# A change to a kernel

A Trainium2 kernel in raw Bass. Each change is traced through the code before it is run; then its result is given, and at the end why.

## The inputs

From the reference program:

~~~python
kernel_name = 'mk_xattn_ffn_d4_seqx_r8_94c0ba'
~~~

The reference program's inputs, by name, type and shape:

~~~text
x: float32 [32, 64, 128]
ctx_1024: float32 [32, 64, 128]
L0_xattn_ln1_g: float32 [128]
L0_xattn_ln1_b: float32 [128]
L0_xattn_ln2_g: float32 [128]
L0_xattn_ln2_b: float32 [128]
L0_xattn_Wq: float32 [128, 1024]
L0_xattn_Wkv: float32 [128, 2048]
L0_xattn_Wo: float32 [1024, 128]
L0_ffn_ln_gamma: float32 [128]
L0_ffn_ln_beta: float32 [128]
L0_ffn_fc1_q: int32 [128, 512]
L0_ffn_fc1_scales: float32 [1, 512]
L0_ffn_fc1_bias: float32 [512]
L0_ffn_fc2_q: int32 [512, 128]
L0_ffn_fc2_scales: float32 [4, 128]
L0_ffn_fc2_bias: float32 [128]
L1_xattn_Wq: float32 [128, 128]
L1_xattn_bq: float32 [128]
L1_xattn_Wk: float32 [128, 128]
L1_xattn_bk: float32 [128]
L1_xattn_Wv: float32 [128, 128]
L1_xattn_bv: float32 [128]
L1_xattn_Wo: float32 [128, 128]
L1_xattn_bo: float32 [128]
L1_ffn_w_r1: float32 [128, 32]
L1_ffn_b_r1: float32 [32]
L1_ffn_w_r2: float32 [32, 8]
L1_ffn_b_r2: float32 [8]
L1_ffn_w_h1: float32 [128, 32]
L1_ffn_b_h1: float32 [32]
L1_ffn_w_h2: float32 [32, 1]
L1_ffn_b_h2: float32 [1]
L1_ffn_expert_w1: float32 [8, 256, 64]
L1_ffn_expert_b1: float32 [8, 64]
L1_ffn_expert_w2: float32 [8, 64, 384]
L1_ffn_expert_b2: float32 [8, 384]
L1_ffn_w_s1: float32 [256, 64]
L1_ffn_b_s1: float32 [64]
L1_ffn_w_s2: float32 [64, 384]
L1_ffn_b_s2: float32 [384]
L1_ffn_shared_weight: float32 []
L1_ffn_w_f1: float32 [128, 256]
L1_ffn_b_f1: float32 [256]
L1_ffn_w_f2: float32 [256, 128]
L1_ffn_b_f2: float32 [128]
L1_ffn_integration_weight: float32 [128]
L1_ffn_mu: float32 [128]
L2_xattn_Wq: float32 [128, 128]
L2_xattn_bq: float32 [128]
L2_xattn_Wk: float32 [128, 128]
L2_xattn_bk: float32 [128]
L2_xattn_Wv: float32 [128, 128]
L2_xattn_bv: float32 [128]
L2_xattn_Wo: float32 [128, 128]
L2_xattn_bo: float32 [128]
L2_ffn_W_in: float32 [128, 512]
L2_ffn_b_in: float32 [512]
L2_ffn_W_out: float32 [512, 128]
L2_ffn_b_out: float32 [128]
L3_xattn_Wq: float32 [128, 128]
L3_xattn_bq: float32 [128]
L3_xattn_Wk: float32 [128, 128]
L3_xattn_bk: float32 [128]
L3_xattn_Wv: float32 [128, 128]
L3_xattn_bv: float32 [128]
L3_xattn_Wo: float32 [128, 128]
L3_xattn_bo: float32 [128]
L3_ffn_gate_w: float32 [8, 128]
L3_ffn_weight: float32 [8, 128, 128]
~~~

## The kernel

This version passes the check below. Parts that the changes do not touch are left out, as marked.

~~~python
from contextlib import ExitStack
import numpy as np
import concourse.bass as bass
from concourse import mybir
F32 = mybir.dt.float32
BF16 = mybir.dt.bfloat16
I32 = mybir.dt.int32
U32 = mybir.dt.uint32
ALU = mybir.AluOpType
ACT = mybir.ActivationFunctionType
AX = mybir.AxisListType
B, S, D = 32, 64, 128
P = 128
TILES = B * S // P
# ... lines 15 to 27 left out
class At:
    def __init__(self, n, pair=None):
        self.n, self.pair = n, pair
    def __sub__(self, k):
        return At(self.n - k, self.pair)
    def times(self, a, b=0):
        v = a * self.n + b
        return v if self.pair is None else self.pair * (2 * a) + v
    def valid(self, tiles):
        return 0 <= self.n < tiles
class Banks:
    def __init__(self):
        self.count = [0] * BANKS
    def plan(self, order, tiles, last):
        fills = Fills({job: b if isinstance(b, tuple) else (b, b) for job, b, _ in order})
        for step in range(tiles + last):
            for job, _, lag in order:
                if 0 <= step - lag < tiles:
                    k = fills.banks[job][(step - lag) % 2]
                    fills.at[job, step - lag] = self.count[k]
                    self.count[k] += 1
        fills.per_pair = [sum((b[0] == k) + (b[1] == k) for b in fills.banks.values()) for k in range(BANKS)]
        return fills
    def plan_chunks(self, jobs, place, before, body, after, pairs):
        fills = Fills({})
        for (job, parity), k in place.items():
# ... lines 54 to 60 left out
        fills.per_pair = [sum(place[job, n % 2] == k for x, n in body for job in jobs.get(x, [])) for k in range(BANKS)]
        return fills
class Fills:
    def __init__(self, banks):
        self.at, self.banks, self.per_pair = {}, banks, None
    def bank(self, job, t):
        return self.banks[job][t.n % 2]
    def before(self, job, t, more=0):
        v = self.at[job, t.n] + more
        return v if t.pair is None else t.pair * self.per_pair[self.bank(job, t)] + v
def run_steps(engine, tiles, last, body):
    lead = last + last % 2
    for n in range(lead):
        body(At(n))
    if tiles > lead:
        with engine.Fori(0, (tiles - lead) // 2) as pair:
            body(At(lead, pair))
            body(At(lead + 1, pair))
    for n in range(max(tiles, lead), tiles + last):
        body(At(n))
# ... lines 81 to 93 left out
ROWS, NROWS = pack([("f0_b2", D), ("a1_bo", D), ("a2_bo", D), ("a3_bo", D), ("f2_bo", D),
# ... lines 95 to 103 left out
def build(nc, A, out, stop=99):
    banks = Banks()
    ctx = ExitStack()
    with ctx:
# ... lines 108 to 110 left out
        def sem(name):
            if name not in sems:
                sems[name] = ctx.enter_context(nc.semaphore(name))
            return sems[name]
# ... lines 115 to 119 left out
        rows = sb("rows", [P, NROWS])
# ... lines 121 to 138 left out
        def mat(table, at, name):
            s, n = at[name]
            return table[:, s:s + n]
# ... lines 142 to 158 left out
        NORMS = 5
# ... lines 160 to 163 left out
        yln = sb("yln", [P, 2, NORMS, D])
# ... lines 165 to 179 left out
        full = [sem(f"bank_full{k}") for k in range(BANKS)]
        free = [sem(f"bank_free{k}") for k in range(BANKS)]
        def fill(pe, plan, job, t):
            pe.wait_ge(free[plan.bank(job, t)], plan.before(job, t, 1))
        def filled(eng, plan, job, t):
            eng.wait_ge(full[plan.bank(job, t)], plan.before(job, t, 1))
        def stored(eng, plan, job, t):
            eng.wait_ge(free[plan.bank(job, t)], plan.before(job, t, 2))
        pe_parts, act_parts, dve_parts, pool_parts, sp_parts = [], [], [], [], []
# ... lines 189 to 194 left out
        loaded = {name: sem(f"loaded_{name}") for name, _, _ in LOADS + LATER}
        def have(eng, *names):
            for n in names:
                eng.wait_ge(loaded[n], 16)
# ... lines 199 to 207 left out
        setup_plan = banks.plan([(f"A{c}", c, 0) for c in range(4)] + [(f"B{c}", 4 + c, 0) for c in range(4)], 1, 0)
        consts_ready = sem("consts_ready")
        bqs_ready = sem("bqs_ready")
        f0w_ready = sem("f0w_ready")
        f0_int = sem("f0_int")
        f1_derived_ready = sem("f1_derived_ready")
        sw_tanh = sem("sw_tanh")
        derived_step = sem("derived_step")
        zeroed = sem("zeroed")
        loaded_be2 = sem("loaded_be2")
# ... lines 218 to 225 left out
        def pe_setup(pe):
            have(pe, "w0")
            for c in range(4):
                fill(pe, setup_plan, f"A{c}", T0)
                for j in range(4):
                    h = 8 * (c // 2) + 2 * j + c % 2
                    p = 64 * (h % 2)
                    m = nc.tensor.matmul(ps(c, D, j * D), mat(w0, W0, "q")[p:p + 64, (h // 2) * D:(h // 2 + 1) * D],
                                         mat(w0, W0, "k")[p:p + 64, (h // 2) * D:(h // 2 + 1) * D], start=True, stop=True)
                m.then_inc(full[c], 1)
            for c in range(4):
                fill(pe, setup_plan, f"B{c}", T0)
                for j in range(4):
                    h = 8 * (c // 2) + 2 * j + c % 2
                    p = 64 * (h % 2)
                    m = nc.tensor.matmul(ps(4 + c, D, j * D), mat(w0, W0, "v")[p:p + 64, (h // 2) * D:(h // 2 + 1) * D],
                                         mat(w0, W0, "o")[p:p + 64, (h // 2) * D:(h // 2 + 1) * D], start=True, stop=True)
# ... lines 243 to 252 left out
        def dve_setup(dve):
            have(dve, "const")
            nc.vector.tensor_copy(identb[:, :], ident)
            nc.vector.tensor_copy(m1b[:, :], mat(const, CONST, "m1"))
            for n in range(2):
                m = nc.vector.tensor_copy(m23b[:, n, :].rearrange("p (h k) -> p h k", k=S),
                                          mat(const, CONST, f"m{n + 2}").unsqueeze(1).to_broadcast((P, 8, S)))
            m.then_inc(consts_ready, 1)
            nc.vector.tensor_copy(selb[:, :, :], mat(const, CONST, "sel")[0:96, :])
# ... lines 262 to 264 left out
            have(dve, "w0q", "rows")
            nc.vector.tensor_copy(f0w1[:, :], w0q[:, 0, :]).then_inc(f0_int, 1)
            nc.vector.tensor_copy(f0w2[:, :, :], w0q[:, 1, :]).then_inc(f0_int, 1)
            nc.vector.tensor_scalar(f0hb[:, :], mat(rows, ROWS, "f0_b2"), 0.5, None, ALU.mult).then_inc(f0_int, 1)
            dve.wait_ge(f0_int, 2)
            nc.vector.scalar_tensor_tensor(out=f0w1[:, :], in0=f0w1[:, :], scalar=-128.0, in1=mat(rows, ROWS, "f0_s1"),
                                           op0=ALU.add, op1=ALU.mult).then_inc(f0w_ready, 1)
            nc.vector.tensor_scalar(f0w2[:, :, :], f0w2[:, :, :], -128.0, 0.5, ALU.add, ALU.mult).then_inc(f0_int, 1)
            dve.wait_ge(f0_int, 4)
            nc.vector.tensor_tensor(f0w2[:, :, :].rearrange("p c d -> p (c d)"), f0w2[:, :, :].rearrange("p c d -> p (c d)"),
                                    mat(rows, ROWS, "f0_s2"), ALU.mult).then_inc(f0w_ready, 1)
        def dve_setup2(dve):
# ... lines 277 to 287 left out
            nc.vector.tensor_scalar(dv("omsw"), dv("tanh"), -0.5, 0.5, ALU.mult, ALU.add)
            nc.vector.tensor_scalar(dv("sw"), dv("tanh"), 0.5, 0.5, ALU.mult, ALU.add).then_inc(f1_derived_ready, 1)
# ... lines 290 to 298 left out
        pe_parts.append(pe_setup)
        act_parts.append(act_setup)
        dve_parts.append(dve_setup)
        dve_parts.append(dve_setup2)
        pool_parts.append(pool_setup)
        class Norm:
            def __init__(self, name, i):
                self.i, self.tiles = i, 0
                self.stats_done, self.var_done, self.eps_added, self.rstd_done, self.y_ready = (
                    sem(f"{name}_{x}") for x in ("stats", "var", "eps", "rstd", "y"))
            def take(self):
                self.tiles += TILES
                return self.tiles - TILES
            def stats(self, dve, src, t, base):
                u, n = t.n % 2, t.times(1, base + 1)
                carry(dve, "dve")
                nc.vector.bn_stats(st[:, u, self.i, :], src).then_inc(self.stats_done, 1)
                dve.wait_ge(self.stats_done, n)
                carry(dve, "dve")
                nc.vector.bn_aggr(mv[:, u, self.i, :], st[:, u, self.i, :]).then_inc(self.var_done, 1)
            def root(self, pool, t, base):
                u, n = t.n % 2, t.times(1, base + 1)
                pool.wait_ge(self.var_done, n)
                pool.tensor_tensor(ve[:, u, self.i:self.i + 1], mv[:, u, self.i, 1:2], epsv[:, 0:1], ALU.add) \
                    .then_inc(self.eps_added, 1)
                pool.wait_ge(self.eps_added, n)
                pool.tensor_tensor(rstd[:, u, self.i:self.i + 1], ve[:, u, self.i:self.i + 1], epsv[:, 1:2], ALU.pow) \
                    .then_inc(self.rstd_done, 1)
            def apply(self, dve, src, t, base):
                u, n = t.n % 2, t.times(1, base + 1)
                dve.wait_ge(self.rstd_done, n)
                nc.vector.tensor_scalar(yln[:, u, self.i, :], src, mv[:, u, self.i, 0:1], rstd[:, u, self.i:self.i + 1],
                                        ALU.subtract, ALU.mult).then_inc(self.y_ready, 1)
        def carry(eng, name):
            eng.sem_inc(sem(f"{name}_carried"), 1)
        normA = Norm("norm", 0)
        normB = Norm("norm2", 1)
# ... lines 336 to 363 stand in the diff
                    nc.vector.scalar_tensor_tensor(out=xt(t), in0=ps(k, P), scalar=scale, in1=xt(t),
                                                   op0=ALU.mult, op1=ALU.add).then_inc(free[k], 1)
                if stats:
# ... lines 367 to 412 stand in the diff
                else:
# ... lines 414 to 426 stand in the diff
                         ("t0a", 7, 3), ("t0b", 4, 3), ("u0a", 5, 3), ("u0b", 6, 3),
                         ("t1a", 7, 3), ("t1b", 4, 3), ("u1a", 5, 3), ("u1b", 6, 3)], TILES, 6)
        tail_a0 = Tail(a0, ["y", f0hb[:, :]], double=True, affine="f0", ready=sem("a0_lnT_ready"))
        used["n"] = 0
# ... lines 431 to 440 left out
        a0_max = sem("a0_max")
        a0_rsum = sem("a0_rsum")
        a0_probs = sem("a0_probs")
        def a0_pe(pe, step):
            t = step - 3
            if t.valid(TILES):
                u = t.n % 2
                for b in range(2):
                    for half in range(2):
                        job = f"s{b}{'ab'[half]}"
                        fill(pe, a0, job, t)
# ... lines 452 to 460 left out
            if t.valid(TILES):
                u = t.n % 2
                fill(pe, a0, "out", t)
# ... lines 464 to 469 left out
            if t.valid(TILES):
                u = t.n % 2
                stored(pe, a0, "lat", t)
                for c in range(4):
                    fill(pe, a0, f"q{c}", t)
# ... lines 475 to 478 left out
                fill(pe, a0, "key", t)
# ... lines 480 to 483 left out
            if t.valid(TILES):
                u = t.n % 2
                fill(pe, a0, "lat", t)
                pe.wait_ge(normC.y_ready, t.times(1, 1))
                nc.tensor.transpose(ps(a0.bank("lat", t), P), yln[:, u, normC.i, :], ident)
                pe.wait_ge(norm02.y_ready, t.times(1, 1))
                nc.tensor.transpose(ps(a0.bank("lat", t), P, P), yln[:, u, norm02.i, :], ident).then_inc(full[a0.bank("lat", t)], 1)
            t = step - 6
            if t.valid(TILES):
                tail_a0.turn(pe, t)
            t = step - 3
            if t.valid(TILES):
                u = t.n % 2
                for b in range(2):
                    for half in range(2):
                        job = f"t{b}{'ab'[half]}"
                        fill(pe, a0, job, t)
# ... lines 501 to 506 left out
                    for half in range(2):
                        job = f"u{b}{'ab'[half]}"
                        fill(pe, a0, job, t)
# ... lines 510 to 512 left out
        def a0_act(act, step):
            t = step - 3
            if t.valid(TILES):
                for b in range(2):
# ... lines 517 to 519 left out
                    for half in range(2):
                        k = a0.bank(f"s{b}{'ab'[half]}", t)
                        for j in range(4):
                            g = 4 * half + j
                            m = nc.scalar.activation(e0[:, b, g, :], ps(k, P, j * P), ACT.Exp, bias=negmax0[:, b, g:g + 1],
# ... lines 525 to 532 left out
            if t.valid(TILES):
                u, k = t.n % 2, a0.bank("lat", t)
                filled(act, a0, "lat", t)
                nc.scalar.activation(kvT[:, u, :, 0:S], ps(k, P).rearrange("p (b k) -> p b k", b=2), ACT.Identity,
                                     bias=vec("ln1_b"), scale=vec("ln1_g"))
                nc.scalar.activation(kvT[:, u, :, S:P], ps(k, P, P).rearrange("p (b k) -> p b k", b=2), ACT.Identity,
                                     bias=vec("ln2_b"), scale=vec("ln2_g")).then_inc(free[k], 1)
            t = step - 6
            if t.valid(TILES):
                tail_a0.store(act, t)
# ... lines 543 to 704 left out
        a1_ctile, a1_max, a1_exp, a1_rsum, a1_probs = (
            sem(f"a1_{x}") for x in ("ctile", "max", "exp", "rsum", "probs"))
# ... lines 707 to 752 left out
        def a1_act(act, step):
# ... lines 754 to 760 left out
            if t.valid(TILES):
# ... lines 762 to 766 left out
                nc.scalar.activation(qk1[:, u, 1, :], ps(k, P, P), ACT.Identity, bias=vec("a1_bk")).then_inc(free[k], 1)
# ... lines 768 to 775 left out
        def a1_dve(dve, step):
# ... lines 777 to 782 left out
            if t.valid(TILES):
                u, k = t.n % 2, a1.bank("att", t)
                filled(dve, a1, "att", t)
                nc.vector.scalar_tensor_tensor(out=y1[:, u, :], in0=ps(k, P), scalar=vec("a1_bv"), in1=cols(lnT, t),
                                               op0=ALU.add, op1=ALU.add).then_inc(free[k], 1)
# ... lines 788 to 823 left out
        ALPHA, BETA, GATE = range(3)
        def parts(it):
            return (BETA, GATE) if it == 0 else (ALPHA, BETA, GATE)
        def turn(new, it, old, it_old):
            return ([(x, new) for x in (("R", "H0", "L", "O", "W") if it == 0 else ("H1",))] + [(f"D{it_old}", old), (f"M{it}", new)]
                    + [(f"E{it_old}", old), (f"Ca{it}", new), (f"Cb{it}", new)] + [(f"F{it_old}", old), (f"G{it_old}", old)]
                    + [(f"Cc{it}", new)])
# ... lines 831 to 882 left out
        def s1(name):
            return [sem(f"f1_{name}{n}") for n in range(2)]
# ... lines 885 to 888 left out
        f1_chain = sem("f1_chain")
# ... lines 890 to 893 left out
        def tiles_ready(eng, tail, t):
            eng.wait_ge(free[tail.plan.banks["lnt"][0]], t.times(TC, tail.plan.at["lnt", 0] + TC + 1))
        def w1(name, a=0, b=None, rows_=P):
            s0, n = W1F[name]
# ... lines 898 to 990 left out
        def f1_act(act, x, t):
            n = t.n % 2
            it = int(x[-1]) if x[-1].isdigit() else 0
            def take(job):
                filled(act, f1, job, t)
                return f1.bank(job, t)
            if x == "R":
                k = take("r1")
                nc.scalar.activation(f1_bb[0:32, n, 1, :], psum[0:32, k, :], ACT.Gelu, bias=vec("b_r1")[0:32, :]).then_inc(free[k], 1)
# ... lines 1000 to 1012 left out
            if x[0] == "H":
                for c in range(EC):
                    k = take(f"h{it}{c}")
                    nc.scalar.activation(f1_H[:, n, c, :], ps(k), ACT.Gelu, bias=vec("b_e1", c)).then_inc(free[k], 1)
                k = take(f"hs{it}")
                nc.scalar.activation(f1_Hs[0:HE, n, :], psum[0:HE, k, :], ACT.Gelu, bias=vec("b_s1")[0:HE, :]).then_inc(free[k], 1)
            if x[0] == "C":
                for s, p in controls(x):
# ... lines 1021 to 1024 left out
                    else:
                        o = f1_tg[:, n, i, :] if p == GATE else f1_ta[n][:, i, :]
                        bias = (dv("hbg") if p == GATE else dv("hba")) if s == "s" else 0.0
                        m = nc.scalar.activation(o, ps(k), ACT.Tanh, bias=bias, scale=0.5)
                    m.then_inc(free[k], 1)
            if x[0] == "D":
# ... lines 1031 to 1034 left out
                nc.scalar.activation(f1_lb[:, n, :, :], f1_lb[:, n, :, :], ACT.Ln, bias=1.0).then_inc(f1_log[n], 1)
                act.preload_act_table(ACT.Gelu)
            if x[0] == "F":
                k = take(f"hh{it}")
                nc.scalar.activation(f1_bb[0:32, n, 0, :], psum[0:32, k, :], ACT.Gelu, bias=vec("b_h1")[0:32, :]).then_inc(free[k], 1)
                for j in range(2):
                    k = take(f"f1{it}{j}")
                    nc.scalar.activation(f1_bb[:, n, 1 + j, :], ps(k), ACT.Gelu, bias=vec("b_f1", j)).then_inc(free[k], 1)
            if x[0] == "G":
                k = take(f"ha{it}")
                if it == 0:
                    act.wait_ge(f1_v[n], f1n(t, 1, 1))
                nc.scalar.activation(f1_lb[:, n, 0, :], ps(k), ACT.Tanh, bias=dv("hbh2"), scale=0.5).then_inc(free[k], 1)
        def f1_dve(dve, x, t, chain):
            n = t.n % 2
            it = int(x[-1]) if x[-1].isdigit() else 0
            def link(m):
                chain[0] += 1
                m.then_inc(f1_chain, 1)
                dve.wait_ge(f1_chain, chain[0] if t.pair is None else t.pair * CHAIN + chain[0])
            if x == "L":
                k = f1.bank("lg", t)
                filled(dve, f1, "lg", t)
                b_r2 = mat(rows, ROWS, "b_r2").unsqueeze(1).to_broadcast((P, TC, E))
                nc.vector.tensor_tensor(f1_lg[:, n, :, :], ps(k, TC * E).rearrange("p (i e) -> p i e", i=TC), b_r2, ALU.add) \
# ... lines 1060 to 1070 left out
                iota = mat(const, CONST, "iota").unsqueeze(1).unsqueeze(1).to_broadcast((P, TC, 3, E))
# ... lines 1072 to 1076 left out
                for s, sign in ((0, -0.5), (1, 0.5)):
                    nc.vector.tensor_scalar(f1_w[:, n, :, s], f1_th[:, n, :], sign, 0.5, ALU.mult, ALU.add).then_inc(f1_weights[n], 1)
# ... lines 1079 to 1086 left out
            if x[:2] == "Ca":
# ... lines 1088 to 1091 left out
                nc.vector.tensor_scalar(f1_N[n], f1_X[:, n, :], -1.0, vec("mu"), ALU.mult, ALU.add).then_inc(f1_err[n], 1)
# ... lines 1093 to 1095 left out
            if x[0] == "E":
# ... lines 1097 to 1099 left out
                if it:
                    v = f1_V[:, n, :].unsqueeze(1).to_broadcast((P, 3, C1))
                    link(nc.vector.scalar_tensor_tensor(out=f1_ta[n], in0=f1_ta[n], scalar=1.0, in1=v, op0=ALU.add, op1=ALU.mult))
# ... lines 1103 to 1105 left out
                if it:
                    link(nc.vector.scalar_tensor_tensor(out=f1_lb[:, n, :, :], in0=f1_ta[n], scalar=0.5, in1=f1_lb[:, n, :, :],
                                                        op0=ALU.mult, op1=ALU.add))
                link(nc.vector.tensor_tensor(f1_lb[:, n, :, :], f1_lb[:, n, :, :], f1_cw[:, n, :, :], ALU.mult))
                link(nc.vector.scalar_tensor_tensor(out=f1_tg[:, n, :, :], in0=f1_tg[:, n, :, :], scalar=1.0, in1=f1_lb[:, n, :, :],
                                                    op0=ALU.add, op1=ALU.mult))
                link(nc.vector.tensor_tensor(f1_tg[:, n, 0, :], f1_tg[:, n, 0, :], f1_tg[:, n, 1, :], ALU.add))
                link(nc.vector.tensor_tensor(f1_tg[:, n, 0, :], f1_tg[:, n, 0, :], f1_tg[:, n, 2, :], ALU.add))
                nc.vector.scalar_tensor_tensor(out=f1_N[n], in0=f1_tg[:, n, 0, :], scalar=0.05, in1=f1_X[:, n, :],
                                               op0=ALU.mult, op1=ALU.add).then_inc(f1_xnext[n], 1)
                if it == 0:
                    link(nc.vector.tensor_tensor(f1_V[:, n, :], f1_lb[:, n, 0, :], f1_lb[:, n, 1, :], ALU.add))
                    nc.vector.tensor_tensor(f1_V[:, n, :], f1_V[:, n, :], f1_lb[:, n, 2, :], ALU.add).then_inc(f1_v[n], 1)
            if x[0] == "G":
# ... lines 1120 to 1123 left out
                nc.vector.tensor_scalar(f1_lb[:, n, 1, :], ps(k), vec("b_f2"), dv("hiw"), ALU.add, ALU.mult).then_inc(free[k], 1)
                stored(dve, f1, f"f2{it}", t)
                stored(dve, f1, f"ha{it}", t)
                link(nc.vector.scalar_tensor_tensor(out=f1_lb[:, n, 1, :], in0=f1_lb[:, n, 0, :], scalar=1.0, in1=f1_lb[:, n, 1, :],
                                                    op0=ALU.add, op1=ALU.mult))
                nc.vector.tensor_tensor(f1_X[:, n, :], f1_X[:, n, :], f1_lb[:, n, 1, :], ALU.add).then_inc(f1_x[n], 1)
            if x == "Z":
                k = f1.bank("xo", t)
                filled(dve, f1, "xo", t)
                nc.vector.tensor_tensor(cols(x_tok, t, C1), cols(x_tok, t, C1), ps(k), ALU.add).then_inc(free[k], 1)
# ... lines 1134 to 1146 left out
        def f1_run(engine, stage):
# ... lines 1148 to 1150 left out
            start = chain[0]
            with engine.Fori(0, PAIRS - 1) as pair:
                for x, n in BODY:
                    stage(x, At(n, pair), chain)
            assert chain[0] - start in (0, CHAIN), chain
# ... lines 1156 to 1175 stand in the diff
            for n in range(2):
                nc.vector.tensor_scalar(f1_cw[:, n, 0, :], f1_cw[:, n, 0, :], 0.0, dv("sw"), ALU.mult, ALU.add)
        def f1_pe_first(pe):
            have(pe, "w1f")
            pe.wait_ge(f1_derived_ready, 2)
        pe_parts.append(f1_pe_first)
        pe_parts.append(lambda e: f1_run(e, lambda x, t, c: f1_pe(e, x, t)))
        act_parts.append(lambda e: e.wait_ge(f1_derived_ready, 1))
        act_parts.append(lambda e: e.preload_act_table(ACT.Gelu))
        act_parts.append(lambda e: f1_run(e, lambda x, t, c: f1_act(e, x, t)))
# ... lines 1186 to 1195 stand in the diff
        def sp_load_later(sp):
            f1_over(sp)
            for name, dst, src in LATER:
                sp.dma_start(dst, src).then_inc(loaded[name], 16)
        sp_parts.append(sp_load_later)
# ... lines 1201 to 1207 left out
        e2 = carve(2 * 2 * PAIR2 * S).rearrange("p (u b g k) -> p u b g k", u=2, b=2, g=PAIR2)
        pT2 = carve(2 * 4 * P).rearrange("p (b j q) -> p b j q", b=2, j=4)
        o2 = carve(2 * 2 * D).rearrange("p (u b d) -> p u b d", u=2, b=2)
        oT2 = carve(P)
        max2 = carve(2 * PAIR2).rearrange("p (b g) -> p b g", b=2)
# ... lines 1213 to 1225 stand in the diff
                    for b in range(2):
                        k = a.bank(f"s{b}", t)
                        fill(pe, a, f"s{b}", t)
                        nc.tensor.matmul(ps(k), identb[:, :], m23b[:, n - 2, :], start=True, stop=False)
                        if b == 0:
# ... lines 1231 to 1236 left out
                if t.valid(TILES):
                    k = a.bank("av", t)
                    fill(pe, a, "av", t)
                    stored(pe, a, "vt", t)
# ... lines 1241 to 1247 left out
                if t.valid(TILES):
                    k = a.bank("vt", t)
                    fill(pe, a, "vt", t)
# ... lines 1251 to 1254 left out
                if t.valid(TILES):
                    k = a.bank("out", t)
                    fill(pe, a, "out", t)
                    stored(pe, a, "cb", t)
                    nc.tensor.matmul(ps(k, D), oT2, wgt(n, "o"), start=True, stop=True).then_inc(full[k], 1)
                t = step - 5
                if t.valid(TILES):
                    k = a.bank("cb", t)
                    fill(pe, a, "cb", t)
                    pe.wait_ge(scaled, t.times(1, 1))
                    for b in range(2):
                        m = nc.tensor.matmul(ps(k, S, b * S), o2[:, t.n % 2, b, :], mat(const, CONST, "two"), start=True, stop=True)
                    m.then_inc(full[k], 1)
                t = step
                if t.valid(TILES):
                    k = a.bank("qkv", t)
                    if t.n == 0:
                        have(pe, "cT")
                    fill(pe, a, "qkv", t)
                    nc.tensor.matmul(ps(k, P, P), wgt(n, "k"), cols(cT, t), start=True, stop=True)
                    nc.tensor.matmul(ps(k, P, 2 * P), wgt(n, "v"), cols(cT, t), start=True, stop=True)
                    lnT_of(pe, before, t)
                    nc.tensor.matmul(ps(k, P), wgt(n, "q"), cols(lnT, t), start=True, stop=True).then_inc(full[k], 1)
                t = step - 3
                if t.valid(TILES):
                    for b in range(2):
                        k = a.bank(f"t{b}", t)
                        fill(pe, a, f"t{b}", t)
                        pe.wait_ge(exped, t.times(2, b + 1))
                        for j in range(4):
                            m = nc.tensor.transpose(ps(k, P, j * P), e2[:, t.n % 2, b, 2 * j:2 * j + 2, :].rearrange("p g k -> p (g k)"), ident)
                        m.then_inc(full[k], 1)
# ... lines 1287 to 1293 stand in the diff
                        stored(act, a, f"s{b}", t)
                        nc.scalar.activation(e2[:, t.n % 2, b, :, :], e2[:, t.n % 2, b, :, :], ACT.Exp).then_inc(exped, 1)
                t = step - 2
                if t.valid(TILES):
                    k = a.bank("vt", t)
                    filled(act, a, "vt", t)
                    if t.n == 0:
                        act.wait_ge(cleared, 1)
                    for r in range(2):
                        rows_ = slice(r * S, (r + 1) * S)
                        m = nc.scalar.activation(Vx[rows_, t.n % 2, :, :].rearrange("p b (j c) -> p b j c", c=32)[:, :, :, r * 16:(r + 1) * 16],
                                                  ps(k, 2 * D)[rows_, :].rearrange("p (b j c) -> p b j c", b=2, c=32)[:, :, :, r * 16:(r + 1) * 16], ACT.Copy)
                    m.then_inc(free[k], 1)
                t = step - 5
                if t.valid(TILES):
                    k = a.bank("cb", t)
                    filled(act, a, "cb", t)
                    nc.scalar.activation(oT2, ps(k, P), ACT.Copy).then_inc(free[k], 1)
                t = step
                if t.valid(TILES):
                    u, k = t.n % 2, a.bank("qkv", t)
                    filled(act, a, "qkv", t)
                    nc.scalar.activation(q2[:, u, :], ps(k, P), ACT.Identity, bias=bqs[:, n - 1:n], scale=DH2 ** -0.5)
                    nc.scalar.activation(kT2[:, u, :], ps(k, P, P), ACT.Identity, bias=vec(f"a{n}_bk"))
                    nc.scalar.activation(vT2[:, u, :, :, :],
                                         ps(k, P, 2 * P).rearrange("p (b k) -> p b k", b=2).unsqueeze(2).to_broadcast((P, 2, 2, S)),
                                         ACT.Identity, bias=vec(f"a{n}_bv")).then_inc(free[k], 1)
                t = step - 3
                if t.valid(TILES):
                    for b in range(2):
                        k = a.bank(f"t{b}", t)
                        filled(act, a, f"t{b}", t)
                        nc.scalar.activation(pT2[:, b, :, :], ps(k), ACT.Copy).then_inc(free[k], 1)
# ... lines 1327 to 1333 stand in the diff
                        k = a.bank(f"s{b}", t)
                        filled(dve, a, f"s{b}", t)
                        nc.vector.tensor_reduce(max2[:, b, :], ps(k).rearrange("p (g k) -> p g k", g=PAIR2), AX.X, ALU.max).then_inc(maxed, 1)
                t = step - 2
# ... lines 1338 to 1345 left out
                if t.valid(TILES):
                    tail.add(dve, t, stats=False)
                t = step - 3
                if t.valid(TILES):
                    dve.wait_ge(exped, t.times(2, 2))
                    nc.vector.tensor_reduce(sum2, e2[:, t.n % 2, :, :, :], AX.X, ALU.add).then_inc(summed, 1)
                t = step - 6
                if t.valid(TILES):
                    tail.stats(dve, t)
                t = step - 4
                if t.valid(TILES):
                    k = a.bank("av", t)
                    filled(dve, a, "av", t)
# ... lines 1359 to 1367 left out
                t = step - 4
                if t.valid(TILES):
                    stored(dve, a, "av", t)
                    dve.sem_inc(scaled, 1)
# ... lines 1372 to 1384 stand in the diff
                t = step
                if t.valid(TILES):
                    u = t.n % 2
                    stored(pool, a, "qkv", t)
                    if t.n >= 2:
                        filled(pool, a, "s1", t - 2)
                    pool.tensor_tensor(qm[:, u, :, :, :], q2[:, u, :].rearrange("p (b q) -> p b q", b=2).unsqueeze(2).to_broadcast((P, 2, H2, S)),
                                       mat(const, CONST, "head").unsqueeze(1).unsqueeze(3).to_broadcast((P, 2, H2, S)), ALU.mult) \
                        .then_inc(spread, 1)
# ... lines 1394 to 1412 stand in the diff
        hq2 = carve(2 * FC * P).rearrange("p (u c t) -> p u c t", u=2, c=FC)
        hr2 = carve(2 * FC * P).rearrange("p (u c t) -> p u c t", u=2, c=FC)
        win2 = carve(F0)
        win2t = carve(F0).rearrange("p (c k) -> p c k", c=FC)
# ... lines 1417 to 1421 left out
        def sm(name, i=0, n=None):
            s0, w = small[name]
            return small2[:, s0 + i:s0 + (w if n is None else i + n)]
        f2s = banks.plan([("xmax", 1, 0), ("xall", 2, 0), ("wt", 0, 0)], 1, 0)
        f2h = banks.plan([(f"h{i}{c}", 4 * (i % 2) + c, 0) for i in range(CHUNKS) for c in range(FC)]
                         + [("hmax", 0, 0), ("hall", 1, 0)], 1, 0)
        f2 = banks.plan([("out", (2, 3), 1), ("lnt", 7, 2)], TILES, 2)
        tail_f2 = Tail(f2, [mat(rows, ROWS, "a3_bo")])
        f2_step = sem("f2_step")
        f2_wt, f2_xmax, f2_xtop, f2_xq, f2_gelu, f2_wout, f2_hmax, f2_htop, f2_hscale, f2_rounded, f2_hq = (
            sem(f"f2_{x}") for x in ("wt", "xmax", "xtop", "xq", "gelu", "wout", "hmax", "htop", "hscale", "rounded", "hq"))
        ones_row = mat(const, CONST, "selw")[0:1, 0:P]
        def f2_dve_first(dve):
# ... lines 1435 to 1454 left out
            for name, w, inv, scale in (("in", win2t, "win_inv", "win_scale"), ("out", wout2, "wout_inv", "wout_scale")):
                raw = mat(w2f, W2F, name).rearrange("p (c k) -> p c k", c=FC)
# ... lines 1457 to 1462 left out
                link(nc.vector.tensor_scalar(w, w, MAGIC, None, ALU.add))
# ... lines 1464 to 1469 left out
            stored(dve, tail_a2.plan, "lnt", At(TILES - 1))
# ... lines 1471 to 1473 left out
            for i in range(CHUNKS):
                x = lnT[:, i * C1:(i + 1) * C1]
                link(nc.vector.tensor_scalar(x, x, sm("x_scale"), MAGIC, ALU.mult, ALU.add))
# ... lines 1477 to 1488 left out
        def f2_pe_first(pe):
            def all_largest(name, plan, own, top, job, job_all):
                pe.wait_ge(own, 1)
                fill(pe, plan, job, T0)
                nc.tensor.transpose(psum[0:1, plan.bank(job, T0), 0:P], sm(name), ident).then_inc(full[plan.bank(job, T0)], 1)
                pe.wait_ge(top, 1)
                fill(pe, plan, job_all, T0)
# ... lines 1496 to 1499 left out
            fill(pe, f2s, "wt", T0)
# ... lines 1501 to 1504 left out
            for i in range(CHUNKS):
                pe.wait_ge(f2_xq, i + 1)
                for c in range(FC):
                    k = f2h.bank(f"h{i}{c}", T0)
                    fill(pe, f2h, f"h{i}{c}", T0)
                    nc.tensor.matmul(ps(k), win2[:, c * P:(c + 1) * P], lnT[:, i * C1:(i + 1) * C1], start=True, stop=True).then_inc(full[k], 1)
            all_largest("h_max", f2h, f2_hmax, f2_htop, "hmax", "hall")
        def f2_act_first(act):
# ... lines 1513 to 1516 left out
            for i in range(CHUNKS):
                for c in range(FC):
                    k = f2h.bank(f"h{i}{c}", T0)
                    filled(act, f2h, f"h{i}{c}", T0)
                    nc.scalar.activation(hid2[:, c, i * C1:(i + 1) * C1], ps(k), ACT.Gelu, bias=vec("f2_bin", c), scale=sm("gelu", c, 1)) \
                        .then_inc(free[k], 1)
            act.wait_ge(f2_hscale, 1)
        def f2_pe(pe, step):
            t = step - 1
            if t.valid(TILES):
                k = f2.bank("out", t)
                fill(pe, f2, "out", t)
# ... lines 1529 to 1533 left out
            if t.valid(TILES):
                tail_f2.turn(pe, t)
        def f2_act(act, step):
            t = step
            if t.valid(TILES):
# ... lines 1539 to 1541 left out
                act.sem_inc(sem("act_carried"), 1)
                nc.scalar.activation(hr2[:, t.n % 2, :, :], h, ACT.Identity, bias=MAGIC, scale=sm("h_scale")).then_inc(f2_rounded, 1)
# ... lines 1544 to 1580 left out
        f3_step, f3_gap, f3_exp, f3_xs, f3_scaled, f3_half, f3_summed, f3_added = (
            sem(f"f3_{x}") for x in ("step", "gap", "exp", "xs", "scaled", "half", "summed", "added"))
# ... lines 1583 to 1627 left out
        def f3_act(act, step):
            t = step
            if t.valid(TILES):
                if t.n >= 2:
                    filled(act, f3, "pb", t - 2)
                act.sem_inc(sem("act_carried"), 1)
                nc.scalar.activation(xs3[:, t.n % 2, :], cols(lnT, t), ACT.Copy).then_inc(f3_xs, 1)
        def f3_dve(dve, step):
# ... lines 1636 to 1649 left out
            if t.valid(TILES):
                dve.wait_ge(f3_summed, t.times(1, 1))
                nc.vector.tensor_tensor(xt(t), xt(t), y3[:, t.n % 2, :], ALU.add).then_inc(f3_added, 1)
        def f3_pool(pool, step):
            t = step - 2
            if t.valid(TILES):
# ... lines 1656 to 1658 left out
                pool.tensor_tensor(p[:, 0:512], p[:, 0:512], p[:, 512:1024], ALU.add).then_inc(f3_half, 1)
                pool.wait_ge(f3_half, t.times(2, 1))
                pool.tensor_tensor(p[:, 0:256], p[:, 0:256], p[:, 256:512], ALU.add).then_inc(f3_half, 1)
# ... lines 1662 to 1664 left out
                pool.tensor_tensor(y3[:, u, :], p[:, 0:128], p[:, 128:256], ALU.add).then_inc(f3_summed, 1)
# ... lines 1666 to 1672 left out
        out_stored = sem("out_stored")
# ... lines 1674 to 1731 left out
def kernel(**i):
# ... lines 1733 to 1745 left out
    rows = {"f0_b2": i["L0_ffn_fc2_bias"], "a1_bo": i[a1 + "bo"], "a2_bo": i[a2 + "bo"], "a3_bo": i[a3 + "bo"],
# ... lines 1747 to 1779 left out
~~~

## The check

Each version is built for the chip and then run in the instruction-level simulator with its race detector on. The run must end, and the outputs must be finite and agree with the reference within bounds. A version can fail by a data race, a semaphore race, a deadlock, NaN or inf, wrong values, a read of memory that it has not written, or a refusal by the build. The simulator fills memory that was never written with NaN and refuses most reads of bytes that still belong to an earlier tile. The race detector takes semaphore waits and drains, with what follows from them, as order. Queue order serves between TensorE's matmuls and transposes, except in the row-tile case below; on another engine it does not order a compute instruction's write after an earlier compute instruction's read, whatever the distance. It also counts as data races, when nothing orders them, two engines on one PSUM bank and 32-partition quadrant, reads included; two matmuls from different row tiles of one tiling mode into one bank and quadrant; and two Pool instructions in which different Q7 cores both read or both write the same 16 partitions, the cores being counted from each operand's start partition. A wait on an engine's compute instruction covers its earlier compute instructions. Most reads of SBUF or PSUM bytes last written under another tensor's name are refused, padding included.

## Change 1, to the kernel above

~~~diff
--- before.py
+++ after.py
@@ -336,28 +336,29 @@
         norm0 = Norm("norm0", 2)
         norm02 = Norm("norm02", 3)
         normC = Norm("normc", 4)
-        bias_added = sem("bias_added")
+        normF = Norm("normf", 2)
         tails = []
         def cols(table, t, n=P):
             return table[:, t.n * n:(t.n + 1) * n] if t.pair is None else table[:, bass.ds(t.times(n), n)]
         def xt(t):
             return cols(x_tok, t)
         class Tail:
-            def __init__(self, plan, bias, double=False, affine=None, ready=None):
+            def __init__(self, plan, bias, double=False, affine=None, ready=None, job="lnt", norm=None):
+                self.job, self.norm = job, norm or normA
                 self.ready = ready
                 self.plan, self.bias, self.double, self.affine = plan, bias, double, affine
                 self.l = len(tails)
-                self.base = normA.take()
+                self.base = self.norm.take()
                 self.base2 = normB.take() if double else None
                 self.prev = tails[-1] if tails else None
-                self.biasbase = 0 if self.prev is None else self.prev.biasbase + len(self.prev.bias) * TILES
+                self.bias_added = sem(f"bias_added{self.l}")
                 tails.append(self)
             def add(self, dve, t, job="out", scale=None, stats=True):
                 k = self.plan.bank(job, t)
                 filled(dve, self.plan, job, t)
                 if self.prev is not None and self.prev.bias:
                     n = len(self.prev.bias)
-                    dve.wait_ge(bias_added, t.times(n, self.prev.biasbase + n))
+                    dve.wait_ge(self.prev.bias_added, t.times(n, n))
                 if scale is None:
                     nc.vector.tensor_tensor(xt(t), xt(t), ps(k, P), ALU.add).then_inc(free[k], 1)
                 else:
@@ -367,46 +368,46 @@
                     self.stats(dve, t, job)
             def stats(self, dve, t, job="out"):
                 stored(dve, self.plan, job, t)
-                normA.stats(dve, xt(t), t, self.base)
+                self.norm.stats(dve, xt(t), t, self.base)
             def root(self, pool, t):
-                normA.root(pool, t, self.base)
+                self.norm.root(pool, t, self.base)
             def turned(self, dve, t):
-                k = self.plan.bank("lnt", t)
+                k = self.plan.bank(self.job, t)
                 if t.n >= 2:
-                    filled(dve, self.plan, "lnt", t - 2)
+                    filled(dve, self.plan, self.job, t - 2)
                 elif t.pair is not None:
-                    dve.wait_ge(full[k], self.plan.before("lnt", t, 1 - self.plan.per_pair[k]))
+                    dve.wait_ge(full[k], self.plan.before(self.job, t, 1 - self.plan.per_pair[k]))
             def apply(self, dve, t):
                 if not self.double:
                     self.turned(dve, t)
-                normA.apply(dve, xt(t), t, self.base)
+                self.norm.apply(dve, xt(t), t, self.base)
             def add_bias(self, pool, t):
                 n = len(self.bias)
                 if n:
-                    pool.wait_ge(normA.y_ready, t.times(1, self.base + 1))
+                    pool.wait_ge(self.norm.y_ready, t.times(1, self.base + 1))
                 for k, b in enumerate(self.bias):
-                    b = yln[:, t.n % 2, 0, :] if isinstance(b, str) else b
+                    b = yln[:, t.n % 2, self.norm.i, :] if isinstance(b, str) else b
                     if k:
-                        pool.wait_ge(bias_added, t.times(n, self.biasbase + k))
+                        pool.wait_ge(self.bias_added, t.times(n, k))
                     carry(pool, "pool")
-                    pool.tensor_tensor(xt(t), xt(t), b, ALU.add).then_inc(bias_added, 1)
+                    pool.tensor_tensor(xt(t), xt(t), b, ALU.add).then_inc(self.bias_added, 1)
             def stats2(self, dve, t):
-                dve.wait_ge(normA.y_ready, t.times(1, self.base + 1))
-                normB.stats(dve, yln[:, t.n % 2, 0, :], t, self.base2)
+                dve.wait_ge(self.norm.y_ready, t.times(1, self.base + 1))
+                normB.stats(dve, yln[:, t.n % 2, self.norm.i, :], t, self.base2)
             def root2(self, pool, t):
                 normB.root(pool, t, self.base2)
             def apply2(self, dve, t):
                 self.turned(dve, t)
-                normB.apply(dve, yln[:, t.n % 2, 0, :], t, self.base2)
+                normB.apply(dve, yln[:, t.n % 2, self.norm.i, :], t, self.base2)
             def turn(self, pe, t):
-                norm, base = (normB, self.base2) if self.double else (normA, self.base)
-                k = self.plan.bank("lnt", t)
-                fill(pe, self.plan, "lnt", t)
+                norm, base = (normB, self.base2) if self.double else (self.norm, self.base)
+                k = self.plan.bank(self.job, t)
+                fill(pe, self.plan, self.job, t)
                 pe.wait_ge(norm.y_ready, t.times(1, base + 1))
                 nc.tensor.transpose(ps(k, P), yln[:, t.n % 2, norm.i, :], ident).then_inc(full[k], 1)
             def store(self, act, t):
-                k = self.plan.bank("lnt", t)
-                filled(act, self.plan, "lnt", t)
+                k = self.plan.bank(self.job, t)
+                filled(act, self.plan, self.job, t)
                 if self.affine:
                     m = nc.scalar.activation(cols(lnT, t), ps(k, P), ACT.Identity, bias=vec(self.affine + "_b"),
                                              scale=vec(self.affine + "_g"))
@@ -414,13 +415,13 @@
                     m = nc.scalar.activation(cols(lnT, t), ps(k, P), ACT.Copy)
                 m.then_inc(free[k], 1)
                 if self.ready is not None:
-                    stored(act, self.plan, "lnt", t)
+                    stored(act, self.plan, self.job, t)
                     act.sem_inc(self.ready, 1)
         def lnT_of(eng, tail, t):
             if tail.ready is not None:
                 eng.wait_ge(tail.ready, t.times(1, 1))
             else:
-                stored(eng, tail.plan, "lnt", t)
+                stored(eng, tail.plan, tail.job, t)
         a0 = banks.plan([("s0a", 0, 3), ("s0b", 1, 3), ("s1a", 2, 3), ("s1b", 3, 3), ("out", 4, 4),
                          ("q0", 5, 2), ("q1", 6, 2), ("q2", 7, 2), ("q3", 4, 2), ("key", 5, 2),
                          ("lat", 7, 1), ("lnt", 6, 6),
@@ -1156,20 +1157,6 @@
             chain[0] = start + (PAIRS - 1) * (chain[0] - start)
             for x, n in AFTER:
                 stage(x, At(n), chain)
-        n1 = banks.plan([("lnt", 7, 1)], TILES, 1)
-        tail_f1 = Tail(n1, [mat(rows, ROWS, "a2_bo")])
-        def n1_dve(dve, step):
-            t = step
-            if t.valid(TILES):
-                if t.n == 0:
-                    f1_over(dve)
-                normA.stats(dve, xt(t), t, tail_f1.base)
-                tail_f1.apply(dve, t)
-        def n1_pool(pool, step):
-            t = step
-            if t.valid(TILES):
-                tail_f1.root(pool, t)
-                tail_f1.add_bias(pool, t)
         def f1_dve_setup(dve):
             dve.wait_ge(f1_derived_ready, 1)
             nc.vector.memset(f1_oh, 0.0)
@@ -1186,10 +1173,6 @@
         dve_parts.append(f1_dve_setup)
         dve_parts.append(lambda e: f1_run(e, lambda x, t, c: f1_dve(e, x, t, c)))
         pool_parts.append(lambda e: f1_run(e, lambda x, t, c: f1_pool(e, x, t)))
-        pe_parts.append(lambda e: run_steps(e, TILES, 1, lambda s: (s - 1).valid(TILES) and tail_f1.turn(e, s - 1)))
-        act_parts.append(lambda e: run_steps(e, TILES, 1, lambda s: (s - 1).valid(TILES) and tail_f1.store(e, s - 1)))
-        dve_parts.append(lambda e: run_steps(e, TILES, 1, lambda s: n1_dve(e, s)))
-        pool_parts.append(lambda e: run_steps(e, TILES, 1, lambda s: n1_pool(e, s)))
         def f1_over(eng):
             for n in range(2 * PAIRS - 2, 2 * PAIRS):
                 stored(eng, f1, "xo", At(n))
@@ -1213,13 +1196,19 @@
         sum2 = carve(2 * PAIR2).rearrange("p (b g) -> p b g", b=2)
         rsum2 = carve(2 * PAIR2).rearrange("p (b g) -> p b g", b=2)
         rsm2 = carve(2 * PAIR2 * 2).rearrange("p (g r) -> p g r", r=2)
-        def attention(n, before, bias):
-            a = banks.plan([("s0", 0, 2), ("s1", 1, 2), ("av", 4, 4), ("vt", 5, 2), ("out", 6, 6), ("cb", 5, 5),
-                            ("qkv", 6, 0), ("t0", 2, 3), ("t1", 3, 3), ("lnt", 7, 8)], TILES, 8)
+        def attention(n, before, bias, own=None):
+            late = 0 if own is None else 2
+            jobs = [("s0", 0, 2), ("s1", 1, 2), ("av", 4, 4), ("vt", 5, 2), ("out", 6, 6), ("cb", 5, 5),
+                    ("qkv", 6, 0), ("t0", 2, 3), ("t1", 3, 3), ("lnt", 7, 8)]
+            jobs = [(job, k, lag + late) for job, k, lag in jobs] + ([("lnt0", 7, 1)] if late else [])
+            a = banks.plan(jobs, TILES, 8 + late)
+            if late:
+                before = Tail(a, own, job="lnt0", norm=normF)
             tail = Tail(a, bias)
             cleared, spread, maxed, exped, summed, inverted, masked, scaled = (
                 sem(f"a{n}_{x}") for x in ("cleared", "spread", "max", "exp", "sum", "rsum", "masked", "scaled"))
-            def on_pe(pe, step):
+            def on_pe(pe, first):
+                step = first - late
                 t = step - 2
                 if t.valid(TILES):
                     u = t.n % 2
@@ -1287,7 +1276,10 @@
                 t = step - 8
                 if t.valid(TILES):
                     tail.turn(pe, t)
-            def on_act(act, step):
+                if late and (first - 1).valid(TILES):
+                    before.turn(pe, first - 1)
+            def on_act(act, first):
+                step = first - late
                 t = step - 2
                 if t.valid(TILES):
                     for b in range(2):
@@ -1327,7 +1319,10 @@
                 t = step - 8
                 if t.valid(TILES):
                     tail.store(act, t)
-            def on_dve(dve, step):
+                if late and (first - 1).valid(TILES):
+                    before.store(act, first - 1)
+            def on_dve(dve, first):
+                step = first - late
                 t = step - 2
                 if t.valid(TILES):
                     for b in range(2):
@@ -1372,13 +1367,22 @@
                 t = step - 7
                 if t.valid(TILES):
                     tail.apply(dve, t)
+                if late and (first - 1).valid(TILES):
+                    before.apply(dve, first - 1)
+                if late and first.valid(TILES):
+                    if first.n == 0:
+                        f1_over(dve)
+                    before.norm.stats(dve, xt(first), first, before.base)
                 t = step - 3
                 if t.valid(TILES):
                     dve.wait_ge(inverted, t.times(1, 1))
                     nc.vector.tensor_tensor(rsm2, rsum2.rearrange("p b g -> p (b g)").unsqueeze(2).to_broadcast((P, 2 * PAIR2, 2)),
                                             mat(const, CONST, "half").unsqueeze(1).to_broadcast((P, 2 * PAIR2, 2)), ALU.mult) \
                         .then_inc(masked, 1)
-            def on_pool(pool, step):
+            def on_pool(pool, first):
+                step = first - late
+                if late and first.valid(TILES):
+                    before.root(pool, first)
                 t = step - 6
                 if t.valid(TILES):
                     tail.root(pool, t)
@@ -1394,19 +1398,21 @@
                 t = step - 7
                 if t.valid(TILES):
                     tail.add_bias(pool, t)
+                if late and (first - 1).valid(TILES):
+                    before.add_bias(pool, first - 1)
             def pool_clear(pool):
                 if n == 2:
                     f1_over(pool)
                 pool.memset(Vx.rearrange("p u b d -> p (u b d)"), 0.0).then_inc(cleared, 1)
                 pool.wait_ge(cleared, 1)
-            pe_parts.append(lambda e: run_steps(e, TILES, 8, lambda s: on_pe(e, s)))
+            pe_parts.append(lambda e: run_steps(e, TILES, 8 + late, lambda s: on_pe(e, s)))
             act_parts.append(lambda e: e.preload_act_table(ACT.Exp))
-            act_parts.append(lambda e: run_steps(e, TILES, 8, lambda s: on_act(e, s)))
-            dve_parts.append(lambda e: run_steps(e, TILES, 8, lambda s: on_dve(e, s)))
+            act_parts.append(lambda e: run_steps(e, TILES, 8 + late, lambda s: on_act(e, s)))
+            dve_parts.append(lambda e: run_steps(e, TILES, 8 + late, lambda s: on_dve(e, s)))
             pool_parts.append(pool_clear)
-            pool_parts.append(lambda e: run_steps(e, TILES, 8, lambda s: on_pool(e, s)))
+            pool_parts.append(lambda e: run_steps(e, TILES, 8 + late, lambda s: on_pool(e, s)))
             return tail
-        tail_a2 = attention(2, tail_f1, [mat(rows, ROWS, "f2_bo")])
+        tail_a2 = attention(2, None, [mat(rows, ROWS, "f2_bo")], own=[mat(rows, ROWS, "a2_bo")])
         CHUNKS = B * S // C1
         used["n"] = 0
         hid2 = carve(FC * B * S).rearrange("p (c t) -> p c t", c=FC)
~~~

### Trace

1. The hunks in order.
- Norms and Tail head: `bias_added` becomes one semaphore per Tail; `normF = Norm("normf", 2)` is added, using slot 2 of `st`, `mv`, `ve`, `rstd`, `yln`; Tail gains `job` and `norm`.
- Tail methods: `"lnt"` becomes `self.job`, `normA` becomes `self.norm`, and `biasbase` goes.
- Store tail and `lnT_of`: the same renaming.
- f1 block: plan `n1` (bank 7), `tail_f1`, `n1_dve`, `n1_pool` go.
- Parts: the four n1 `run_steps` go.
- `attention`: `late` is 2 for n=2; all lags grow by 2; job `("lnt0", 7, 1)` is added.
- on_pe, on_act, on_dve, on_pool: `step = first - late`; turn, store, apply, stats, root, add_bias of the first norm are inserted.
- Launch: last is `8 + late`, and attention 2 gets `own`.

2. Bias counts. Each Tail's semaphore starts at 0. With n biases, tile t makes n increments. `self.prev.bias_added, t.times(n, n)` waits for n·t+n: for a0's tail (n=2) tile 0 waits 2 and tile 15 waits 32. The inner wait `t.times(n, k)` gives 2t+1 before the second add. Within pairs `times` adds `pair * 2a`, which is right. Does `tail` in attention 2 find the correct predecessor? `before = Tail(a, own, ...)` is appended just before `tail = Tail(a, bias)`, so `tails[-1]` is `before`, n=1, waiting t+1. Attention 2's tail takes its `base` from `normA.take()`, and the f1 tail neither takes nor increments normA any more. The counts agree. Left-out uses of the old `bias_added` name cannot be checked.

3. Loop shape. TILES = 32·64/128 = 16. For attention 2, last=10, so lead=10: prologue first=0..9, Fori of 3 pairs over 10..15, epilogue 16..25. In the loop `step` is At(8, pair), At(9, pair), the same numbers as before the change, with pairs 0..2 instead of 0..3. Steps 14 and 15 are now static. The last lnt, tile 15, is at first=25. All jobs run through steps 10..15: lnt begins at 10, lnt0 covers 1..16, qkv covers 2..17. Hence `per_pair` is valid for every bank.

4. Bank 7. Let B be the count at entry. lnt0 tiles 0..8 take B..B+8 at steps 1..9. Step 10: lnt0 of tile 9 must follow lnt of tile 0, since the list puts lnt0 last; they take B+10 and B+9. Step 11: lnt 1 is B+11, lnt0 10 is B+12. `per_pair[7]` is 4. PE issues `tail.turn` and then `before.turn`; ACT issues `tail.store` and then `before.store`. The order matches. Step 12 gives lnt 2 at B+13, equal to B+9+4. Each fill waits `free` for the preceding store, so PE and ACT never share the bank at one time.

5. The special wait in `turned`. For the tail, apply is at step-7, which is tile number 1 or 2 in the loop. For n=1, pair 0, it waits `full[7]` at B+11+1-4 = B+8, the fill of lnt0 tile 7, made at PE step 8 while DVE is at step 10. That is reachable. Pair 1 waits B+12, the fill B+11, which is lnt tile 1: right for tile 3. For lnt0, apply handles At(9) and At(10), so it takes the `t.n >= 2` branch: tile 9 waits for tile 7's transpose. So `yln[:, u, 2, :]` is rewritten only after PE has read it.

6. Can the four engines block in a cycle? PE's `before.turn(first - 1)` waits normF.y_ready, produced by DVE in the same step at `before.apply(dve, first - 1)`. Its rstd comes from Pool's root in step first-1. DVE's earlier waits in the step include those for PE jobs s, out, av, all issued by PE before the turns, and for ACT's exp of tile step-3, issued one step earlier.
 Pool opens the step with `before.root(pool, first)`, which waits for DVE's stats near the end of the DVE step. Does DVE need Pool's same step before that? `tail.apply` of step-7 needs the root of a tile that Pool handled as step-6, one step earlier. Pool's body is root, spread and add_bias; it produces no `inverted` or `masked`. By line numbers nothing of Pool is left out. No cycle there.
 PE's qkv of tile first-2 waits `stored(eng, tail.plan, tail.job, t)`, a store made at ACT step first-1. PE's s job needs spread of tile step-2, older. DVE lines 1338-1345 and 1359-1367 are left out.

7. First trips. DVE first=0: `f1_over(dve)`, stats of tile 0. Pool: root 0. first=1: DVE apply 0, then stats 1; PE transposes 0; ACT stores lnT 0; Pool adds bias. first=2: qkv of tile 0 runs. Last: first=16 applies tile 15; first=17 runs qkv 15.

8. normF slots against reuse. Could `mv[:, u, 2, :]` be overwritten while apply of tile t-2 still reads it? `bn_aggr` follows `dve.wait_ge(self.stats_done, n)`; that wait is on a later DVE instruction and covers apply t-2. `st`: bn_stats of t overwrites what bn_aggr t-2 read; DVE waited rstd_done of t-1, and Pool reached that through var_done, so it is ordered. `rstd`: Pool writes after var_done of t, an instruction behind apply t-2. `ve`: Pool's wait on var_done t follows DVE's wait on rstd_done t-1, so the pow of t-2 is complete. Across phases, norm0's a0 uses of slot 2 lie before a1 and f1, whose waits separate them. The tensor names are unchanged.

9. x_tok. Pool's bias add of tile t waits y_ready, so bn_stats and apply have read it. DVE's `tail.add` for tile step-6 waits `prev.bias_added`. Meanwhile DVE's stats touch another tile's columns. No gap.

10. lnT. `before.store` writes tile first-1; `tail.store` writes tile first-10, whose qkv read was at first-8, and ACT passed `filled` on that qkv. The first overwrite after f1 follows DVE's `f1_over` through apply, transpose and `full[7]`.

11. Removed waits. The n1 block held `f1_over(dve)`, and Pool's root came after it. Now Pool goes straight to `pool_clear`, whose own `if n == 2: f1_over(pool)` precedes the memset of Vx. ACT's q2, kT2 and vT2 writes are behind qkv, hence behind the lnt0 store and DVE's `f1_over`. `f1_over` waits on the last two Z instructions on DVE, which cover earlier DVE work; PE's xo matmuls precede them. The left-out f1 Pool and ACT tails are not checked individually, but the two xo results follow from them as far as the printed stages show.

12. Operands and capacity. Pool touches only SBUF (`xt`, `mv`, `rows`). The PE transpose of a [128,128] fp32 tile goes to bank 7, as in other tails. No SBUF allocation grows, since slot 2 already exists. Five norm semaphores and a handful of bias semaphores are added; the Trainium skill's overview page gives 256 per core, and the total cannot be formed but the growth is small.

13. Weighing. No fault followed from the traced lines. The riskiest access is bank 7 shared by lnt0 and lnt; the matching order in plan, PE and ACT plus `fill` on `free[7]` closes it. The second is Pool waiting early on DVE stats, closed by apply lagging root by one step. The remainder is left-out lines only. The forecast is a pass.

Verdict before the run: it passes the check (chance of passing: 87 in 100).

### Result

The version passed the check.

## Why change 1 passed

A near version deadlocked:

~~~text
DeadlockException: Deadlock detected!
simulate(): machine quiescent with 56 timeline(s) still parked — deadlock:
  core 0 I-2550: parked on SemWait { wait: SyncWait { sync_type: semaphore, id: 141, ant_name: Some("norm_y"), wait_mode: sem_ge_imm, wait_value: Some(56), wait_reg: None }, receive_overhead_ns: 29 }
  core 0 I-5085: parked on SemWait { wait: SyncWait { sync_type: semaphore, id: 107, ant_name: Some("bank_full7"), wait_mode: sem_ge_imm, wait_value: Some(117), wait_reg: None }, receive_overhead_ns: 8 }
[cut]
~~~

From that version to this one (the hunks that bear on the fault; one other is left out):

~~~diff
--- before.py
+++ after.py
@@ -337,5 +337,5 @@
         norm02 = Norm("norm02", 3)
         normC = Norm("normc", 4)
-        bias_added = sem("bias_added")
+        normF = Norm("normf", 2)
         tails = []
         def cols(table, t, n=P):
@@ -344,13 +344,13 @@
             return cols(x_tok, t)
         class Tail:
-            def __init__(self, plan, bias, double=False, affine=None, ready=None, job="lnt"):
-                self.job = job
+            def __init__(self, plan, bias, double=False, affine=None, ready=None, job="lnt", norm=None):
+                self.job, self.norm = job, norm or normA
                 self.ready = ready
                 self.plan, self.bias, self.double, self.affine = plan, bias, double, affine
                 self.l = len(tails)
-                self.base = normA.take()
+                self.base = self.norm.take()
                 self.base2 = normB.take() if double else None
                 self.prev = tails[-1] if tails else None
-                self.biasbase = 0 if self.prev is None else self.prev.biasbase + len(self.prev.bias) * TILES
+                self.bias_added = sem(f"bias_added{self.l}")
                 tails.append(self)
             def add(self, dve, t, job="out", scale=None, stats=True):
@@ -369,7 +369,7 @@
             def stats(self, dve, t, job="out"):
                 stored(dve, self.plan, job, t)
-                normA.stats(dve, xt(t), t, self.base)
+                self.norm.stats(dve, xt(t), t, self.base)
             def root(self, pool, t):
-                normA.root(pool, t, self.base)
+                self.norm.root(pool, t, self.base)
             def turned(self, dve, t):
                 k = self.plan.bank(self.job, t)
@@ -381,25 +381,25 @@
                 if not self.double:
                     self.turned(dve, t)
-                normA.apply(dve, xt(t), t, self.base)
+                self.norm.apply(dve, xt(t), t, self.base)
             def add_bias(self, pool, t):
                 n = len(self.bias)
                 if n:
-                    pool.wait_ge(normA.y_ready, t.times(1, self.base + 1))
+                    pool.wait_ge(self.norm.y_ready, t.times(1, self.base + 1))
                 for k, b in enumerate(self.bias):
-                    b = yln[:, t.n % 2, 0, :] if isinstance(b, str) else b
+                    b = yln[:, t.n % 2, self.norm.i, :] if isinstance(b, str) else b
                     if k:
-                        pool.wait_ge(bias_added, t.times(n, self.biasbase + k))
+                        pool.wait_ge(self.bias_added, t.times(n, k))
                     carry(pool, "pool")
-                    pool.tensor_tensor(xt(t), xt(t), b, ALU.add).then_inc(bias_added, 1)
+                    pool.tensor_tensor(xt(t), xt(t), b, ALU.add).then_inc(self.bias_added, 1)
             def stats2(self, dve, t):
-                dve.wait_ge(normA.y_ready, t.times(1, self.base + 1))
-                normB.stats(dve, yln[:, t.n % 2, 0, :], t, self.base2)
+                dve.wait_ge(self.norm.y_ready, t.times(1, self.base + 1))
+                normB.stats(dve, yln[:, t.n % 2, self.norm.i, :], t, self.base2)
             def root2(self, pool, t):
                 normB.root(pool, t, self.base2)
             def apply2(self, dve, t):
                 self.turned(dve, t)
-                normB.apply(dve, yln[:, t.n % 2, 0, :], t, self.base2)
+                normB.apply(dve, yln[:, t.n % 2, self.norm.i, :], t, self.base2)
             def turn(self, pe, t):
-                norm, base = (normB, self.base2) if self.double else (normA, self.base)
+                norm, base = (normB, self.base2) if self.double else (self.norm, self.base)
                 k = self.plan.bank(self.job, t)
                 fill(pe, self.plan, self.job, t)
@@ -1204,5 +1204,5 @@
             a = banks.plan(jobs, TILES, 8 + late)
             if late:
-                before = Tail(a, own, job="lnt0")
+                before = Tail(a, own, job="lnt0", norm=normF)
             tail = Tail(a, bias)
             cleared, spread, maxed, exped, summed, inverted, masked, scaled = (
@@ -1373,5 +1373,5 @@
                     if first.n == 0:
                         f1_over(dve)
-                    normA.stats(dve, xt(first), first, before.base)
+                    before.norm.stats(dve, xt(first), first, before.base)
                 t = step - 3
                 if t.valid(TILES):
~~~

The change could most easily break where two norms of one DVE pass share cumulative counters. `stats` increments, then waits `t.times(1, base + 1)`, so a semaphore must receive one tail's 16 tiles before the next tail's. In attention 2, the first norm (tile `first`) alternates with the attention's tail (tile `step - 6`, so `first - 8`).

The near version counted both on normA. PE's wait for 56 on `norm_y` fits `before.turn(pe, first - 1)` at first=8, tile 7, with a base of 48; the message names neither the engine nor the line. At first=8, DVE meets `tail.stats` for tile 0 with base 64. It needs 65 on `stats_done`, but 48 + 8 + 1 = 57 have been issued, and the missing increments lie behind this wait on the same queue. `before.apply` of tile 7 never runs, `norm_y` stays at 55, PE's transpose waits, and `bank_full7` stays below 117, which fits ACT's store of that tile.

`before = Tail(a, own, job="lnt0", norm=normF)` and `self.base = self.norm.take()` prevent this: the first norm counts from 0 on normF's semaphores and uses slot 2, so normA sees only the tail. `self.bias_added` likewise separates Pool's counts. The deciding rule, counts met in one queue's order, comes from the code; the message shows the stall.

The trace in hindsight. The forecast was right. Step 2 decided it: "the f1 tail neither takes nor increments normA any more". Step 13 ranked bank 7 as riskiest, whereas the near run shows that the shared norm counters were the sharper risk. Steps 2, 6, 8 and 11 rested partly on left-out lines: other uses of the old `bias_added` name, the DVE lines around `tail.add`, the separation of earlier slot 2 uses, and the end of f1. Step 12's fp32 `yln` is an assumption, because the allocator is left out. The pass settles these doubts for the simulator's check; no chip run is shown.

To carry over. When a norm is interleaved with another inside one pipelined pass, check that each has its own cumulative semaphores and scratch slot, by recounting the increments issued before the first wait of the second.
